# A change to a kernel

A Trainium2 kernel in raw Bass. Each change is traced through the code before it is run; then its result is given, and at the end why.

## The inputs

From the reference program:

~~~python
kernel_name = 'mk_adaln_d1_jaxref_r4_3fa73c'
~~~

The reference program's inputs, by name, type and shape:

~~~text
L0_attn_h_t: float32 [4, 1024, 256]
L0_attn_W_DQ: float32 [256, 32]
L0_attn_b_DQ: float32 [32]
L0_attn_W_UQ: float32 [32, 1024]
L0_attn_b_UQ: float32 [1024]
L0_attn_W_DKV: float32 [256, 32]
L0_attn_b_DKV: float32 [32]
L0_attn_W_UK: float32 [32, 1024]
L0_attn_b_UK: float32 [1024]
L0_attn_W_UV: float32 [32, 1024]
L0_attn_b_UV: float32 [1024]
L0_attn_W_QR: float32 [32, 256]
L0_attn_b_QR: float32 [256]
L0_attn_W_KR: float32 [256, 32]
L0_attn_b_KR: float32 [32]
L0_attn_W_O: float32 [1024, 256]
L0_attn_b_O: float32 [256]
L0_ffn_router_w: float32 [8, 256]
L0_ffn_w1: float32 [8, 256, 1024]
L0_ffn_b1: float32 [8, 1024]
L0_ffn_w2: float32 [8, 1024, 256]
L0_ffn_b2: float32 [8, 256]
L0_c: float32 [4, 256]
L0_wmod: float32 [256, 1536]
~~~

## The kernel

This version passes the check below. Parts that the changes do not touch are left out, as marked.

~~~python
from contextlib import ExitStack
import numpy as np
import concourse.bass as bass
from concourse import mybir
fp32 = mybir.dt.float32
fp16 = mybir.dt.float16
bf16 = mybir.dt.bfloat16
i32 = mybir.dt.int32
u32 = mybir.dt.uint32
ALU = mybir.AluOpType
ACT = mybir.ActivationFunctionType
AX = mybir.AxisListType
P = 128
B, S, D = 4, 1024, 256
H, DK, DC, DR = 8, 128, 32, 32
E, F = 8, 1024
N = B * S
CAP = -(-3 * N // (2 * E))
KD = D // P
ST = S // P
# ... lines 21 to 24 left out
HALF = 512
LR = DC + DR
QROWS = 3 * DC + 2
SCALE = float(DK + DR) ** -0.5
EPS = 1e-5
VC = 2 * DC + 1
# ... lines 31 to 33 left out
QRING = 3
def adaln_block(nc, h_t, W_DQ, b_DQ, W_UQ, b_UQ, W_DKV, b_DKV, W_UK, b_UK, W_UV, b_UV, W_QR, b_QR,
# ... lines 36 to 43 left out
    with ctx:
        def sem(name):
            return ctx.enter_context(nc.semaphore(name))
        def sb(scope, name, shape, dt=fp32):
            return scope.enter_context(nc.sbuf_tensor(name, shape, dt))
# ... lines 49 to 54 left out
        mod = sb(ctx, "mod", [P, B, 4, D])
# ... lines 56 to 75 left out
        KA = sb(inner, "KA", [P, N], fp16)
        KC = sb(inner, "KC", [P, B, HALF], fp16)
        KB = sb(inner, "KB", [LR + 1, N], fp16)
        CQ = sb(inner, "CQ", [QROWS, N], fp16)
        VV = sb(inner, "VV", [P, NT, VP], fp16)
# ... lines 81 to 97 left out
        silc = sb(one, "silc", [P, B, KD])
        silrep = sb(one, "silrep", [P, B, KD, P])
        bvrep = sb(one, "bvrep", [P, H, P])
        onesrow = sb(one, "onesrow", [1, P])
        shiftT = sb(one, "shiftT", [P, 4, B])
# ... lines 103 to 111 left out
        hT = sb(one, "hT", [P, KD, S])
        sign = sb(one, "sign", [P, 2, D])
        size = sb(one, "size", [P, 2, D])
        t_ps = [ps(one, f"t_ps{n}", [P, HALF]) for n in range(3)]
        k_ps = ps(one, "k_ps", [P, S])
        q_ps = ps(one, "q_ps", [P, S])
        v_ps = ps(one, "v_ps", [P, ST, P], fp16)
        x_in = [sem(f"x_in{b}") for b in range(B)]
        rows_in = sem("rows_in")
        shift_in = sem("shift_in")
        up_in = sem("up_in")
        latent_in = sem("latent_in")
        gates_in = sem("gates_in")
        wo_in = sem("wo_in")
        const_p = sem("const_p")
        turned_rows = sem("turned_rows")
        cols_done = sem("cols_done")
        silu_done = sem("silu_done")
        shift_ready = sem("shift_ready")
        shift_done = sem("shift_done")
        side_ready = sem("side_ready")
        side_done = sem("side_done")
        prep = sem("prep")
        gate_steps = sem("gate_steps")
        ln_v = sem("ln_v")
        ln_var = sem("ln_var")
        ln_rstd = sem("ln_rstd")
        ln_xn = sem("ln_xn")
        xT_ready = sem("xT_ready")
        hT_ready = sem("hT_ready")
        kq_ready = sem("kq_ready")
        hi_done = sem("hi_done")
# ... lines 144 to 149 stand in the diff
            def _(sp):
                def load(dst, src, sm):
                    sp.dma_start(dst, src).then_inc(sm, 16)
                def load_x(b):
                    load(xs[:, b * ST:(b + 1) * ST, :], x_tiles[:, b * ST:(b + 1) * ST, :], x_in[b])
                load(rows[0:64, :], b1.rearrange("e (f p) -> (e f) p", p=P), rows_in)
                load(rows[64:80, :], router_w.rearrange("e (k p) -> (e k) p", p=P), rows_in)
                load_x(0)
                wm_k = wmod.rearrange("(k p) n -> p k n", p=P)
                load(wm[:, :, 0:2 * D], wm_k[:, :, 0:2 * D], shift_in)
                for r in range(3):
                    load(uq[r * DC:(r + 1) * DC, :], W_UQ, up_in)
                    load(qr[r * DC:(r + 1) * DC, :, :], W_QR.rearrange("c (h r) -> c h r", r=DR), up_in)
                for r in range(2):
                    row = b_UQ.rearrange("(a n) -> a n", a=1)
                    load(uq[3 * DC + r:3 * DC + r + 1, :], row, up_in)
                    load(qr[3 * DC + r:3 * DC + r + 1, :, :], b_QR.rearrange("(a h r) -> a h r", a=1, r=DR), up_in)
                load(ukv[0:DC, :], W_UK, up_in)
                load(ukv[DC:2 * DC, :], W_UV, up_in)
                load_x(1)
                load(wo[:], W_O.rearrange("(h d) n -> d h n", d=DK), wo_in)
                load(bo[:], b_O.rearrange("(a n) -> a n", a=1), wo_in)
                load(wm[:, :, 2 * D:6 * D], wm_k[:, :, 2 * D:6 * D], gates_in)
                load_x(2)
# ... lines 174 to 180 left out
            def _(ac):
                def load(dst, src, sm):
                    ac.dma_start(dst, src).then_inc(sm, 16)
                load(rows[80:88, :], c.rearrange("b (k p) -> (b k) p", p=P), rows_in)
                load(rows[88:96, :], b_UV.rearrange("(h d) -> h d", d=DK), rows_in)
                for r in range(2):
                    load(wk[:, :, r * LR:r * LR + DC], W_DKV.rearrange("(k p) n -> p k n", p=P), latent_in)
                    load(wk[:, :, r * LR + DC:(r + 1) * LR], W_KR.rearrange("(k p) n -> p k n", p=P), latent_in)
                    load(bk[r * LR:r * LR + DC, :], b_DKV.rearrange("(p a) -> p a", a=1), latent_in)
                    load(bk[r * LR + DC:(r + 1) * LR, :], b_KR.rearrange("(p a) -> p a", a=1), latent_in)
# ... lines 191 to 193 left out
                ac.wait_ge(cols_done, 1)
                nc.scalar.activation(silc[:], cols[:, 80:88].rearrange("p (b k) -> p b k", k=KD),
                                     ACT.Silu).then_inc(silu_done, 1)
                def features(b):
                    if b == 0:
                        ac.wait_ge(shift_done, 2)
                    else:
                        ac.wait_ge(kq_ready, 2 * b)
                    for g in range(2):
                        for k in range(KD):
                            n = 4 * b + 2 * g + k
                            ac.wait_ge(xT_ready, n + 1)
                            nc.scalar.activation(hT[:, k, g * HALF:(g + 1) * HALF], t_ps[n % 2][:],
                                                 ACT.Identity, scale=shiftT[:, 2 + k, b:b + 1],
                                                 bias=shiftT[:, k, b:b + 1]).then_inc(hT_ready, 1)
                features(0)
                for b in range(B):
                    if b == 0:
                        ac.wait_ge(latent_in, 16 * 14)
                    ac.wait_ge(kq_ready, 2 * b + 1)
                    nc.scalar.activation(KA[:, b * S:(b + 1) * S], k_ps[:], ACT.Identity, bias=bk[:]).then_inc(hi_done, 1)
                    nc.scalar.activation(KC[LR:P, b, :], k_ps[LR:P, HALF:S], ACT.Identity, bias=bk[LR:P, :]).then_inc(hi_done, 1)
                    ac.wait_ge(kq_ready, 2 * b + 2)
                    nc.scalar.activation(CQ[0:3 * DC, b * S:(b + 1) * S], q_ps[0:3 * DC, :], ACT.Identity,
                                         bias=bq[:]).then_inc(hi_done, 1)
                    if b + 1 < B:
                        features(b + 1)
            @block.gpsimd
            def _(pool):
                nc.gpsimd.memset(ident[:], 0.0).then_inc(const_p, 1)
                nc.gpsimd.memset(ident16[:], 0.0).then_inc(const_p, 1)
                nc.gpsimd.memset(upto16[:], 1.0).then_inc(const_p, 1)
                pool.wait_ge(const_p, 3)
                for m in (ident, ident16):
                    nc.gpsimd.affine_select(out=m[:], in_=m[:], compare_op=ALU.not_equal, fill=1.0, base=0,
                                            pattern=[[-1, P]], channel_multiplier=1).then_inc(const_p, 1)
                nc.gpsimd.affine_select(out=upto16[:], in_=upto16[:], compare_op=ALU.is_ge, fill=0.0, base=0,
                                        pattern=[[1, P]], channel_multiplier=-1).then_inc(const_p, 1)
                nc.gpsimd.iota(iota_i[:, 0:E], pattern=[[-1, E]], base=E, channel_multiplier=0).then_inc(const_p, 1)
                nc.gpsimd.iota(iota_i[:, E:2 * E], pattern=[[CAP, E]], base=-1, channel_multiplier=0).then_inc(const_p, 1)
                nc.gpsimd.iota(iota_i[:, 2 * E:2 * E + 1], pattern=[[0, 1]], base=SLOTS, channel_multiplier=1).then_inc(const_p, 1)
                fills = ((ones16[:], 1.0), (onesrow[:], 1.0), (VV[:, :, 2 * DC:VP], 1.0),
                         (KB[LR:LR + 1, :], -1.0), (CQ[3 * DC:QROWS, :], 1.0))
                for n, (dst, value) in enumerate(fills):
                    pool.wait_ge(const_p, 9 + n)
# ... lines 239 to 247 stand in the diff
                nc.vector.memset(minus_half[:], -0.5).then_inc(const_v, 1)
                v.wait_ge(const_v, 2)
                nc.vector.memset(zeros[:].bitcast(i32)[:, :, D:D + 1], NOBODY).then_inc(const_v, 1)
                def spread(b):
                    v.wait_ge(x_in[b], 16)
                    for t in range(ST):
                        nc.vector.bn_stats(stats[:, t, :], xs[:, b * ST + t, :]).then_inc(ln_v, 1)
                    v.wait_ge(ln_v, b * (2 * ST) + ST)
                    for t in range(ST):
                        nc.vector.bn_aggr(mv[:, t, :], stats[:, t, :]).then_inc(ln_v, 1)
                    v.wait_ge(ln_v, (b + 1) * (2 * ST))
                    nc.vector.tensor_scalar(vare[:], mv[:, :, 1], EPS, None, ALU.add).then_inc(ln_var, 1)
                def normalise(b):
                    v.wait_ge(ln_rstd, b + 1)
                    if b:
                        v.wait_ge(xT_ready, 4 * b)
                    for t in range(ST):
                        nc.vector.tensor_scalar(xn[:, t, :], xs[:, b * ST + t, :], mv[:, t, 0:1],
                                                rstd[:, t:t + 1], ALU.subtract, ALU.mult).then_inc(ln_xn, 1)
                def side_out(n):
                    v.wait_ge(side_ready, n + 1)
                    bank = t_ps[2]
                    if n < 2:
# ... lines 271 to 274 left out
                    elif n == 3:
                        g_ps = bank[0:QROWS, 0:H * DC].rearrange("p (h c) -> p h c", h=H)
                        nc.vector.tensor_scalar(G[:, :, 0:DC], g_ps, SCALE, None, ALU.mult).then_inc(prep, 1)
                        nc.vector.tensor_scalar(G[:, :, LR:LR + DC], g_ps, SCALE, None, ALU.mult).then_inc(side_done, 1)
                        for r in range(2):
                            nc.vector.tensor_scalar(G[:, :, r * LR + DC:(r + 1) * LR], qr[:], SCALE, None, ALU.mult).then_inc(prep, 1)
# ... lines 281 to 284 left out
                        nc.vector.tensor_tensor(GQ[64:QROWS, :, :], G[64:QROWS, :, :], GQ[64:QROWS, :, :], ALU.subtract).then_inc(prep, 1)
# ... lines 286 to 291 left out
                    else:
# ... lines 293 to 295 left out
                        if half:
# ... lines 297 to 303 left out
                            nc.vector.scalar_tensor_tensor(g, sign[:], -1.0, g, ALU.add, ALU.mult).then_inc(gate_steps, 1)
                            nc.vector.tensor_scalar(mod[:, b, CB, :], mod[:, b, CB, :], 1.0, None, ALU.add).then_inc(gate_steps, 1)
# ... lines 306 to 311 left out
                nc.vector.tensor_copy(shiftT[:, 0:2, :], t_ps[1][:, 0:2 * B].rearrange("p (m b) -> p m b", b=B)).then_inc(shift_done, 1)
                nc.vector.tensor_scalar(shiftT[:, 2:4, :], t_ps[1][:, 2 * B:4 * B].rearrange("p (m b) -> p m b", b=B),
                                        1.0, None, ALU.add).then_inc(shift_done, 1)
# ... lines 315 to 317 left out
                nc.vector.tensor_copy(silrep[:], silc[:].unsqueeze(3).broadcast_to([P, B, KD, P])).then_inc(cols_done, 1)
# ... lines 319 to 322 left out
                for b in range(B):
                    side_out(4 * b)
                    side_out(4 * b + 1)
                    if b + 1 < B:
                        spread(b + 1)
                    side_out(4 * b + 2)
                    if b + 1 < B:
# ... lines 330 to 332 left out
                    v.wait_ge(hi_done, 3 * b + 2)
                    at = slice(b * S, (b + 1) * S)
                    nc.vector.scalar_tensor_tensor(KA[LR:P, at], k_ps[LR:P, :], bk[LR:P, :], KA[LR:P, at],
                                                   ALU.add, ALU.subtract).then_inc(lo_done, 1)
                    v.wait_ge(hi_done, 3 * b + 3)
                    nc.vector.scalar_tensor_tensor(CQ[DC:2 * DC, at], q_ps[DC:2 * DC, :], bq[DC:2 * DC, :],
                                                   CQ[DC:2 * DC, at], ALU.add, ALU.subtract).then_inc(lo_done, 1)
                    nc.vector.tensor_copy(KB[0:LR, at], KA[0:LR, at])
                    v.wait_ge(v_ready, b + 1)
                    for low in range(2):
                        nc.vector.tensor_copy(VV[:, b * ST:(b + 1) * ST, (1 - low) * DC:(2 - low) * DC],
                                              v_ps[:, :, low * LR:low * LR + DC]).then_inc(v_done, 1)
            @block.tensor
            def _(te):
                mm = nc.tensor.matmul
                def turn(b):
                    for g in range(2):
                        te.wait_ge(ln_xn, b * ST + 4 * g + 4)
                        for k in range(KD):
# ... lines 352 to 354 left out
                            for t in range(4):
                                last = nc.tensor.transpose(t_ps[n % 2][:, t * P:(t + 1) * P],
                                                           xn[:, 4 * g + t, k * P:(k + 1) * P], ident[:])
                            last.then_inc(xT_ready, 1)
                def latent(b, which):
# ... lines 360 to 366 left out
                    for g in range(2):
                        for k in range(KD):
                            last = mm(o[0:m, g * HALF:(g + 1) * HALF], w[:, k, :], hT[:, k, g * HALF:(g + 1) * HALF],
                                      start=k == 0, stop=k == KD - 1)
                    last.then_inc(kq_ready, 1)
                def values(b):
# ... lines 373 to 375 left out
                    for t in range(ST):
                        last = nc.tensor.transpose(v_ps[:, t, :], KA[:, b * S + t * P:b * S + (t + 1) * P], ident16[:])
                    last.then_inc(v_ready, 1)
                def side(n):
# ... lines 380 to 390 left out
                    if n < 2:
                        for h in range(4):
                            last = nc.tensor.transpose(bank[:, h * P:h * P + QROWS], uq[:, (4 * n + h) * DK:(4 * n + h + 1) * DK],
                                                       ident[0:QROWS, 0:QROWS])
                    elif n == 2:
                        for h in range(H):
                            last = nc.tensor.transpose(bank[:, h * 2 * DC:(h + 1) * 2 * DC], ukv[:, h * DK:(h + 1) * DK],
                                                       ident[0:2 * DC, 0:2 * DC])
                    elif n == 3:
                        for h in range(H):
                            last = mm(bank[0:QROWS, h * DC:(h + 1) * DC], uqT[:, h, 0:QROWS], ukvT[:, h, 0:DC], start=True, stop=True)
                    elif n < 6:
                        for h in range(4 * (n - 4), 4 * (n - 3)):
                            r = DC * (h % 4)
                            last = mm(bank[r:r + DC, 0:D], ukvT[:, h, DC:2 * DC], wo[:, h, :], start=True, stop=True)
                    elif n == 6:
                        for h in range(H):
                            mm(bank[:, 0:D], bvrep[:, h, :], wo[:, h, :], start=h == 0, stop=False)
                        last = mm(bank[:, 0:D], onesrow[:], bo[:], start=False, stop=True)
                    else:
                        b, half = (n - 7) // 2, (n - 7) % 2
                        for k in range(KD):
                            last = mm(bank[:], silrep[:, b, k, :], wm[:, k, (2 + 2 * half) * D:(4 + 2 * half) * D],
                                      start=k == 0, stop=k == KD - 1)
                    last.then_inc(side_ready, 1)
# ... lines 416 to 420 left out
                for m in range(4):
                    for k in range(KD):
                        last = mm(t_ps[1][:, m * B:(m + 1) * B], wm[:, k, m * P:(m + 1) * P], silc[:, :, k],
                                  start=k == 0, stop=k == KD - 1)
                last.then_inc(shift_ready, 1)
                te.wait_ge(shift_done, 2)
                for b in range(B):
                    turn(b)
                    if b:
                        values(b - 1)
                    side(4 * b)
                    side(4 * b + 1)
                    latent(b, 0)
                    side(4 * b + 2)
                    latent(b, 1)
                    if 4 * b + 3 < SIDE:
                        side(4 * b + 3)
                values(B - 1)
        one.close()
        two = inner
        latents = ExitStack()
        projb = latents.enter_context(nc.sbuf_tensor("projb", [P, B, KD, D], fp32, side="right"))
        o_n = latents.enter_context(nc.sbuf_tensor("o_n", [P, NT, D], fp32, side="right"))
        QA = sb(two, "QA", [P, QRING, S], fp16)
        QB = sb(two, "QB", [LR + 1, QRING, S], fp16)
        prob = sb(two, "prob", [P, ST, S])
        prob_top = prob[:].bitcast(bf16).rearrange("p k (s w) -> p k s w", w=2)[:, :, :, 1]
        prob_lo = sb(two, "prob_lo", [P, ST, S], fp16)
        part_max = sb(two, "part_max", [P, ST, 2])
# ... lines 450 to 455 stand in the diff
        side_ps = ps(two, "side_ps", [P, HALF])
        acc_ps = ps(two, "acc_ps", [P, ST, P])
        scores_ready = sem("scores_ready")
        exp_done = sem("exp_done")
        sub_pool = sem("sub_pool")
        sub_vector = sem("sub_vector")
# ... lines 462 to 467 stand in the diff
        max_done = sem("max_done")
        mrow_ready = sem("mrow_ready")
        mrow_done = sem("mrow_done")
        mrow_in = [sem(f"mrow_in{n}") for n in range(2)]
        raw_done = sem("raw_done")
        inverse = sem("inverse")
        summed = sem("summed")
        norm_done = sem("norm_done")
        scaled = sem("scaled")
        gbias_done = sem("gbias_done")
        biased = sem("biased")
        HEADS = B * H
        HALVES = (0, 1)
        AHEAD = 4
# ... lines 482 to 487 stand in the diff
            return [k for k in range(ST) if k not in by_vector(n)]
        pool_before = [sum(len(by_pool(m)) for m in range(n)) for n in range(HEADS)]
        vector_before = [sum(len(by_vector(m)) for m in range(n)) for n in range(HEADS)]
        def slots():
            for p in range(-3, HEADS):
                for k in range(ST):
                    yield p, k
        def scores_of(p, k):
            return (p, k + AHEAD) if k + AHEAD < ST else (p + 1, k + AHEAD - ST)
        def maxima_of(p, k):
            n, s = (p + 2, k - FIRST_MAX) if k >= FIRST_MAX else (p + 1, k - FIRST_MAX + ST)
            return n, (2 * s, 2 * s + 1)
        def is_head(n):
            return 0 <= n < HEADS
        with nc.Block() as block:
            @block.sync
            def _(sp):
                for n in range(HEADS):
                    sp.wait_ge(mrow_done, n + 1)
                    sp.dma_start(QB[LR:LR + 1, n % QRING, :].rearrange("a (t q) -> a t q", q=P),
                                 mrow[:, n % 2, :]).then_inc(mrow_in[n % 2], 16)
            @block.tensor
            def _(te):
                mm = nc.tensor.matmul
                def scores(n, k, f):
                    b = n // H
                    i = (n * ST + k) * 2 + f
                    if i >= 2:
                        te.wait_ge(exp_done, i - 1)
                    if k == 0:
                        te.wait_ge(qa_done, 2 * n + f + 1)
                        te.wait_ge(ql_done, 2 * n + f + 1)
                        te.wait_ge(mrow_in[n % 2], 16 * (n // 2 + 1))
                    at = slice(b * S + k * P, b * S + (k + 1) * P)
                    half = slice(f * HALF, (f + 1) * HALF)
                    mm(st_ps[i % 2][:], KA[:, at], QA[:, n % QRING, half], start=True, stop=False)
                    mm(st_ps[i % 2][:], KB[:, at], QB[:, n % QRING, half], start=False, stop=True).then_inc(scores_ready, 1)
                def maxima(n, q):
                    b = n // H
                    i = n * 16 + 2 * q
                    if i >= 2:
# ... lines 529 to 535 stand in the diff
                        te.wait_ge(ql_done, 2 * n + f + 1)
                def side_after_rows(n):
                    if n >= 0:
                        te.wait_ge(mrow_done, n + 1)
                def query(n, f):
                    b, h = n // H, n % H
                    if f == 0:
                        side_after_rows(n - 2)
                    else:
                        side_after_query(n, 0)
                    mm(side_ps[:], GQ[:, h, :], CQ[:, b * S + f * HALF:b * S + (f + 1) * HALF],
                       start=True, stop=True).then_inc(q_ready, 1)
                def max_rows(n):
                    side_after_query(n + 1, 1)
                    side_after_rows(n - 1)
                    te.wait_ge(max_done, n + 1)
                    mm(side_ps[0:ST, 0:P], mz[:], ident16[:], start=True, stop=True).then_inc(mrow_ready, 1)
                def values(n, k):
                    b = n // H
                    if k == 0 and n:
                        te.wait_ge(summed, n)
                        te.wait_ge(raw_done, n)
                    if k in by_vector(n):
                        te.wait_ge(sub_vector, vector_before[n] + by_vector(n).index(k) + 1)
                    else:
                        te.wait_ge(sub_pool, pool_before[n] + by_pool(n).index(k) + 1)
                    for q in range(ST):
                        for i, part in enumerate((prob_top, prob_lo)):
                            last = mm(acc_ps[:, q, 0:VC], part[:, k, q * P:(q + 1) * P], VV[:, b * ST + k, 0:VC],
                                      start=k == 0 and q % 4 == 0 and i == 0, stop=k == 7 and q % 4 == 3 and i == 1)
                    last.then_inc(pv_done, 1)
                for p, k in slots():
                    ns, ks = scores_of(p, k)
                    nm, items = maxima_of(p, k)
                    for f in HALVES:
                        if f == 1 and k == ROW_SLOT and is_head(p + 1):
                            max_rows(p + 1)
                        if is_head(ns):
                            scores(ns, ks, f)
                        if f == 0 and k == ST - 1 and is_head(p):
                            values(p, k)
                        if f == 0 and is_head(nm):
                            maxima(nm, items[0] // 2)
                    if k in QUERY_SLOTS and is_head(p + 3):
                        query(p + 3, QUERY_SLOTS.index(k))
                    if k < ST - 1 and is_head(p):
                        values(p, k)
            @block.scalar
            def _(ac):
                def exponential(n, k, f):
                    i = (n * ST + k) * 2 + f
                    ac.wait_ge(scores_ready, i + 1)
                    if n:
                        ac.wait_ge(pv_done, (n - 1) * ST + k + 1)
                    nc.scalar.activation(prob[:, k, f * HALF:(f + 1) * HALF], st_ps[i % 2][:], ACT.Exp).then_inc(exp_done, 1)
                def query(n, f):
                    ac.wait_ge(q_ready, 2 * n + f + 1)
                    nc.scalar.activation(QA[:, n % QRING, f * HALF:(f + 1) * HALF], side_ps[:], ACT.Copy).then_inc(qa_done, 1)
                def max_rows(n):
                    ac.wait_ge(mrow_ready, n + 1)
# ... lines 596 to 601 stand in the diff
                        ac.wait_ge(summed, n)
                        ac.wait_ge(inverse, n)
# ... lines 604 to 612 stand in the diff
                            out_of_psum(p)
                    if k in QUERY_SLOTS and is_head(p + 3):
                        query(p + 3, QUERY_SLOTS.index(k))
            @block.gpsimd
            def _(pool):
                def prepare(b):
                    nc.gpsimd.tensor_tensor(projb[:, b, :, :], proj[:],
                                            mod[:, b, GA, :].unsqueeze(1).broadcast_to([P, KD, D]), ALU.mult).then_inc(scaled, 1)
                    if b:
                        pool.wait_ge(biased, b)
                    nc.gpsimd.tensor_tensor(gbias[:], attn_bias[:], mod[:, b, GA, :], ALU.mult).then_inc(gbias_done, 1)
                    pool.wait_ge(gbias_done, b + 1)
                    nc.gpsimd.tensor_tensor(x1[:, b * ST:(b + 1) * ST, :], x1[:, b * ST:(b + 1) * ST, :],
                                            gbias[:].unsqueeze(1).broadcast_to([P, ST, D]), ALU.add).then_inc(biased, 1)
                def subtract(n, k):
                    pool.wait_ge(exp_done, (n * ST + k) * 2 + 2)
                    nc.gpsimd.tensor_tensor(prob_lo[:, k, :], prob[:, k, :], prob_top[:, k, :],
                                            ALU.subtract).then_inc(sub_pool, 1)
                def normalise(n):
                    b, h = n // H, n % H
                    pool.wait_ge(summed, n + 1)
                    pool.wait_ge(inverse, n + 1)
                    nc.gpsimd.tensor_tensor(o_n[:, b * ST:(b + 1) * ST, h * DC:(h + 1) * DC], both[:],
                                            rsum[:].unsqueeze(2).broadcast_to([P, ST, DC]), ALU.mult).then_inc(norm_done, 1)
                for b in range(B):
                    prepare(b)
                for p, k in slots():
                    n, kk = scores_of(p, k)
                    if is_head(n) and kk in by_pool(n):
                        subtract(n, kk)
                    if k == 0 and is_head(p - 1):
                        normalise(p - 1)
                normalise(HEADS - 1)
                pool.wait_ge(biased, B)
                pool.wait_ge(scaled, B)
            @block.vector
            def _(v):
                def maxima(n, item):
                    i = n * 16 + item
                    v.wait_ge(smax_ready, i // 2 + 1)
                    if item < 2 and n:
# ... lines 654 to 659 stand in the diff
                        v.wait_ge(mrow_ready, n)
                    nc.vector.tensor_reduce(mz[:], part_max[:], AX.X, ALU.max).then_inc(max_done, 1)
                def query_low(n, f):
                    v.wait_ge(qa_done, 2 * n + f + 1)
                    at = slice(f * HALF, (f + 1) * HALF)
                    nc.vector.tensor_tensor(QB[0:LR, n % QRING, at], side_ps[0:LR, :], QA[0:LR, n % QRING, at],
                                            ALU.subtract).then_inc(ql_done, 1)
                def subtract(n, k):
                    v.wait_ge(exp_done, (n * ST + k) * 2 + 2)
                    nc.vector.tensor_tensor(prob_lo[:, k, :], prob[:, k, :], prob_top[:, k, :],
                                            ALU.subtract).then_inc(sub_vector, 1)
                def add_halves(n):
                    v.wait_ge(pv_done, (n + 1) * ST)
                    v.wait_ge(raw_done, n + 1)
                    if n:
                        v.wait_ge(norm_done, n)
                    nc.vector.tensor_tensor(both[:], acc_ps[:, :, 0:DC], raw[:, :, 0:DC], ALU.add).then_inc(summed, 1)
                    nc.vector.reciprocal(rsum[:], raw[:, :, DC]).then_inc(inverse, 1)
# ... lines 678 to 688 stand in the diff
                    if is_head(ns) and ks in by_vector(ns):
                        subtract(ns, ks)
                    if k == 6 and is_head(p + 3):
                        query_low(p + 3, 0)
                    if k == 0 and is_head(p + 2):
                        query_low(p + 2, 1)
        inner.close()
        four = ExitStack()
        w1f = sb(four, "w1f", [P, KD, F])
        w2f = sb(four, "w2f", [P, FT, D])
        w1h = sb(four, "w1h", [P, 2, KD, F], fp16)
        w1l = sb(four, "w1l", [P, 2, KD, F], fp16)
        w2h = sb(four, "w2h", [P, 2, FT, D], fp16)
        w2l = sb(four, "w2l", [P, 2, FT, D], fp16)
        w1_e = w1.rearrange("e (k p) f -> e p k f", p=P)
        w2_e = w2.rearrange("e (f p) d -> e p f d", p=P)
        w1_in = sem("w1_in")
        w2_in = sem("w2_in")
        w1_high = sem("w1_high")
        w2_high = sem("w2_high")
        w1_low = sem("w1_low")
        w2_low = sem("w2_low")
        tokens_out = sem("tokens_out")
        gates_out = [sem(f"gates_out{n}") for n in range(2)]
# ... lines 713 to 739 left out
        a_ps = [ps(three, f"a_ps{n}", [P, HALF]) for n in range(2)]
# ... lines 741 to 761 left out
        NROUTE = 17
        R_BELOW, R_ONEHOT, R_TOTAL, R_GATE, R_SLOTS = 2, 5, 14, 16, 17
        GROUP = 4
# ... lines 765 to 772 left out
        with nc.Block() as block:
            @block.sync
            def _(sp):
                sp.dma_start(w1f[:], w1_e[0]).then_inc(w1_in, 16)
                sp.dma_start(w2f[:], w2_e[0]).then_inc(w2_in, 16)
                for b in range(B):
# ... lines 779 to 785 left out
                sp.wait_ge(weighted, B * ST)
                sp.dma_start(tbuf_tiles[:, (B - 1) * ST:B * ST, D:2 * D], gb_row[:, (B - 1) % 2, :, :]).then_inc(gates_out[(B - 1) % 2], 16)
# ... lines 788 to 792 left out
            def _(ac):
                def stage_heads(n):
                    ac.wait_ge(o_turned, n + 1)
                    if n >= 2:
                        ac.wait_ge(projected, n - 1)
                    nc.scalar.activation(stage[:, n % 2, :, :], oT_ps[n % 2][:], ACT.Copy).then_inc(staged, 1)
                def divide(n):
                    ac.wait_ge(rstd3_done, n // GROUP + 1)
                    ac.wait_ge(centred, n + 1)
                    nc.scalar.activation(hs[:, n, 0:D], hs[:, n, 0:D], ACT.Copy, scale=rstd3[:, n:n + 1]).then_inc(divided, 1)
                def take_turned(n):
                    ac.wait_ge(turned, n + 1)
                    if n >= 2:
                        ac.wait_ge(logits, n - 1)
                    nc.scalar.activation(hsT[:, n % 2, :, :], tr_ps[n % 2][:], ACT.Copy).then_inc(turned_out, 1)
                def exponentials(b):
                    ac.wait_ge(route, b * NROUTE + R_BELOW)
                    if b:
                        ac.wait_ge(route, (b - 1) * NROUTE + R_TOTAL)
                    nc.scalar.activation(ex[:], below[:], ACT.Exp).then_inc(exps3, 1)
                def weight(n):
                    b = n // ST
                    ac.wait_ge(route, b * NROUTE + R_GATE)
                    if b >= 2:
                        ac.wait_ge(gates_out[b % 2], 16)
                    nc.scalar.activation(gb_row[:, b % 2, n % ST, :], mod[:, b, GB, :], ACT.Copy,
                                         scale=gate_of[:, n:n + 1]).then_inc(weighted, 1)
# ... lines 820 to 832 left out
                ac.wait_ge(w1_in, 16)
                nc.scalar.activation(w1h[:, 0], w1f[:], ACT.Copy).then_inc(w1_high, 1)
                ac.wait_ge(w2_in, 16)
                nc.scalar.activation(w2h[:, 0], w2f[:], ACT.Copy).then_inc(w2_high, 1)
            @block.gpsimd
            def _(pool):
                def power(g):
                    at = slice(g * GROUP, (g + 1) * GROUP)
                    pool.wait_ge(var3_done, g + 1)
                    nc.gpsimd.tensor_tensor(rstd3[:, at], var3[:, at], minus_half[:, 0:GROUP], ALU.pow).then_inc(rstd3_done, 1)
                def modulate(n):
                    pool.wait_ge(divided, n + 1)
                    nc.gpsimd.tensor_tensor(hs[:, n, 0:D], hs[:, n, 0:D], mod[:, n // ST, SB_, :], ALU.add).then_inc(modulated, 1)
# ... lines 846 to 868 left out
            def _(v):
                V = nc.vector
                def residual(n):
                    v.wait_ge(projected, n + 1)
                    V.tensor_tensor(x1[:, n, :], a_ps[n % 2][:, 0:D], x1[:, n, :], ALU.add).then_inc(x1_done, 1)
# ... lines 874 to 879 left out
                def variances(g):
                    at = slice(g * GROUP, (g + 1) * GROUP)
                    v.wait_ge(mean3, (g + 1) * GROUP)
                    V.tensor_scalar(var3[:, at], mv3[:, at, 1], EPS, None, ALU.add).then_inc(var3_done, 1)
                def centre(n):
                    v.wait_ge(mean3, n + 1)
                    V.scalar_tensor_tensor(hs[:, n, 0:D], x1[:, n, :], mv3[:, n, 0:1], mod[:, n // ST, CB, :],
                                           ALU.subtract, ALU.mult).then_inc(centred, 1)
# ... lines 888 to 891 left out
                def choose(b):
                    lg_ps = lp_ps[b % 2][:, 0, :, :]
                    at = b * NROUTE
# ... lines 895 to 898 left out
                    v.wait_ge(route, at + 1)
                    V.tensor_tensor(below[:], lg_ps, wide(top[:]), ALU.subtract).then_inc(route, 1)
                    v.wait_ge(route, at + 2)
                    V.scalar_tensor_tensor(ranked[:], below[:], 0.0, rev_w, ALU.is_equal, ALU.mult).then_inc(route, 1)
                    v.wait_ge(route, at + 3)
# ... lines 904 to 906 left out
                    v.wait_ge(route, at + 4)
                    V.tensor_tensor(onehot[:], rev_w, wide(best[:]), ALU.is_equal).then_inc(route, 1)
                    v.wait_ge(route, at + 5)
                    V.tensor_tensor(ranked[:], first_w, onehot[:], ALU.mult).then_inc(route, 1)
                    v.wait_ge(route, at + 6)
                    V.tensor_reduce(start_of[:], ranked[:], AX.X, ALU.add).then_inc(route, 1)
                def place(b):
                    at = b * NROUTE + 7
# ... lines 915 to 917 left out
                    V.tensor_reduce(seen[:], onehot[:].rearrange("p t e -> p e t"), AX.X, ALU.add).then_inc(route, 1)
                    v.wait_ge(route, at + 1)
                    V.tensor_reduce(pos[:], picked[:], AX.X, ALU.add).then_inc(route, 1)
                    v.wait_ge(route, at + 2)
                    if b:
                        V.tensor_tensor(earlier[:], earlier[:], seen[:], ALU.add).then_inc(route, 1)
                    else:
                        V.tensor_copy(earlier[:], seen[:]).then_inc(route, 1)
                    v.wait_ge(route, at + 3)
                    V.tensor_scalar(kept[:], pos[:], float(CAP), None, ALU.is_le).then_inc(route, 1)
                    V.tensor_tensor(slot_f[:], pos[:], start_of[:], ALU.add).then_inc(route, 1)
                    v.wait_ge(exps3, b + 1)
                    V.tensor_reduce(total[:], ex[:], AX.X, ALU.add).then_inc(route, 1)
                    v.wait_ge(route, at + 6)
                    V.scalar_tensor_tensor(moved[:], slot_f[:], trash[:], kept[:], ALU.subtract, ALU.mult).then_inc(route, 1)
                    v.wait_ge(route, at + 7)
                    V.reciprocal(gate_of[:, tiles], total[:]).then_inc(route, 1)
                    v.wait_ge(route, at + 8)
                    V.tensor_scalar(to_slot[:, tiles], moved[:], trash[:], None, ALU.add).then_inc(route, 1)
# ... lines 937 to 951 left out
                V.tensor_tensor(w1l[:, 0], w1f[:], w1h[:, 0], ALU.subtract).then_inc(w1_low, 1)
                v.wait_ge(w2_high, 1)
                V.tensor_tensor(w2l[:, 0], w2f[:], w2h[:, 0], ALU.subtract).then_inc(w2_low, 1)
            @block.tensor
            def _(te):
                mm = nc.tensor.matmul
                def turn_heads(n):
                    if n >= 2:
                        te.wait_ge(staged, n - 1)
                    for k in range(KD):
                        last = nc.tensor.transpose(oT_ps[n % 2][:, k, :], o_n[:, n, k * P:(k + 1) * P], ident[:])
                    last.then_inc(o_turned, 1)
                def project(n):
# ... lines 965 to 967 left out
                    for a in range(KD):
                        last = mm(a_ps[n % 2][:, 0:D], stage[:, n % 2, a, :], projb[:, n // ST, a, :], start=a == 0, stop=a == KD - 1)
                    last.then_inc(projected, 1)
                def turn(n):
# ... lines 972 to 974 left out
                    for k in range(KD):
                        last = nc.tensor.transpose(tr_ps[n % 2][:, k, :], hs[:, n, k * P:(k + 1) * P], ident[:])
                    last.then_inc(turned, 1)
                def route_logits(n):
# ... lines 979 to 982 left out
                    for k in range(KD):
                        last = mm(lp_ps[b % 2][:, 0, t, :], hsT[:, n % 2, k, :], rwT[:, k, :], start=k == 0, stop=k == KD - 1)
                    last.then_inc(logits, 1)
                def positions(b):
# ... lines 987 to 989 left out
                    mm(flat, upto16[:], onehot[:].rearrange("p t e -> p (t e)"), start=True, stop=False)
                    if b:
                        mm(pos_ps, ones16[:], earlier[:].unsqueeze(1).broadcast_to([P, ST, E]), start=False, stop=False)
                    for t in range(ST - 1):
                        last = mm(pos_ps[:, t + 1:ST, :], ones16[:], onehot[:, t, :].unsqueeze(1).broadcast_to([P, ST - 1 - t, E]),
                                  start=False, stop=t == ST - 2)
                    last.then_inc(pos_ready, 1)
# ... lines 997 to 1020 left out
        NW = CAP // 2
        TURNS = KD * ET // 4
        xt_ps = [ps(four, f"xt_ps{n}", [P, HALF]) for n in range(2)]
        g_ps4 = [ps(four, f"g_ps{n}", [P, 2, HALF]) for n in range(2)]
        y_ps = [ps(four, f"y_ps{n}", [P, HALF]) for n in range(2)]
# ... lines 1026 to 1042 left out
        with nc.Block() as block:
# ... lines 1044 to 1072 left out
            def _(pool):
# ... lines 1074 to 1090 left out
                pool.wait_ge(tokens_out, 16 * 2 * B)
                for n in range(2):
                    pool.wait_ge(gates_out[n], 16 * B // 2)
# ... lines 1094 to 1100 left out
            def _(ac):
                def rows_high(e, r):
                    ac.wait_ge(xt_ready, TURNS * e + r + 1)
                    nc.scalar.activation(xh[:, e % 2, r * HALF:(r + 1) * HALF], xt_ps[(TURNS * e + r) % 2][:],
                                         ACT.Copy).then_inc(xh_done, 1)
                def gelu(e, f):
                    i = FT * e + f
                    ac.wait_ge(up_ready, i + 1)
                    if i >= 3:
                        ac.wait_ge(act_low, i - 2)
                        ac.wait_ge(act_high, i - 2)
                    nc.scalar.activation(act_f[:, i % 3, :].rearrange("p (n c) -> p n c", n=2), g_ps4[i % 2][:, :, 0:NW],
                                         ACT.Gelu, bias=b1T[:, e, f:f + 1]).then_inc(gelu_done, 1)
                def high(e, f):
                    i = FT * e + f
                    if e:
                        ac.wait_ge(y_ready, ET * e)
                    ac.wait_ge(gelu_done, i + 1)
                    nc.scalar.activation(act_h[:, f, :], act_f[:, i % 3, :], ACT.Copy).then_inc(act_high, 1)
                def up_weights_high(e):
                    ac.wait_ge(w1_in, 16 * (e + 1))
                    nc.scalar.activation(w1h[:, e % 2], w1f[:], ACT.Copy).then_inc(w1_high, 1)
                def down_weights_high(e):
                    ac.wait_ge(w2_in, 16 * (e + 1))
# ... lines 1125 to 1142 left out
            def _(v):
                V = nc.vector
                def rows_low(e, r):
                    at = slice(r * HALF, (r + 1) * HALF)
                    v.wait_ge(xh_done, TURNS * e + r + 1)
                    V.tensor_tensor(xl[:, e % 2, at], xt_ps[(TURNS * e + r) % 2][:], xh[:, e % 2, at],
                                    ALU.subtract).then_inc(xl_done, 1)
                def low(e, f):
                    i = FT * e + f
                    v.wait_ge(act_high, i + 1)
                    V.tensor_tensor(act_l[:, f, :], act_f[:, i % 3, :], act_h[:, f, :], ALU.subtract).then_inc(act_low, 1)
                def up_weights_low(e):
                    v.wait_ge(w1_high, e + 1)
                    V.tensor_tensor(w1l[:, e % 2], w1f[:], w1h[:, e % 2], ALU.subtract).then_inc(w1_low, 1)
                def down_weights_low(e):
                    v.wait_ge(w2_high, e + 1)
                    V.tensor_tensor(w2l[:, e % 2], w2f[:], w2h[:, e % 2], ALU.subtract).then_inc(w2_low, 1)
                def base(e, s):
# ... lines 1161 to 1166 left out
                    V.tensor_tensor(yo[:, s, :], y_ps[s % 2][:, 0:D], b2w[:, e % 2, :], ALU.add).then_inc(y_based, 1)
# ... lines 1168 to 1173 left out
                def whole(e, s):
                    i = ET * e + s
                    v.wait_ge(y_gated, i + 1)
                    V.tensor_tensor(yo[:, s, :], yo[:, s, :], tb[:, s, 0:D], ALU.add).then_inc(y_whole, 1)
# ... lines 1178 to 1196 left out
            def _(te):
                mm = nc.tensor.matmul
                def turn(e, r):
# ... lines 1200 to 1203 left out
                    for n in range(4 * r, 4 * r + 4):
                        k, s = n // ET, n % ET
                        last = nc.tensor.transpose(xt_ps[i % 2][:, (n % 4) * P:(n % 4 + 1) * P],
                                                   xb[:, e % XB, s, k * P:(k + 1) * P], ident[:])
                    last.then_inc(xt_ready, 1)
                def up(e, f):
# ... lines 1210 to 1215 left out
                    for w, x, c in ((w1h, xh, 0), (w1h, xl, 1), (w1l, xh, 2)):
                        for k in range(KD):
                            for n in range(2):
                                last = mm(g_ps4[i % 2][:, n, 0:NW], w[:, u, k, f * P:(f + 1) * P],
                                          x[:, u, k * CAP + n * NW:k * CAP + (n + 1) * NW],
                                          start=c == 0 and k == 0, stop=c == 2 and k == KD - 1)
                    last.then_inc(up_ready, 1)
                def down(e, s):
# ... lines 1224 to 1228 left out
                    for f in range(FT):
                        if s == 0:
                            te.wait_ge(act_low, FT * e + f + 1)
                        for x, w, c in ((act_h, w2h, 0), (act_h, w2l, 1), (act_l, w2h, 2)):
                            last = mm(y_ps[s % 2][:, 0:D], x[:, f, s * P:(s + 1) * P], w[:, u, f, :],
                                      start=c == 0 and f == 0, stop=c == 2 and f == FT - 1)
                    last.then_inc(y_ready, 1)
# ... lines 1236 to 1252 left out
def kernel(**inputs):
# ... lines 1254 to 1261 left out
    result = nc.dram_tensor("out_0", (B, S, D), fp32, kind="ExternalOutput").ap()
# ... lines 1263 to 1265 left out
~~~

## The check

Each version is built for the chip and then run in the instruction-level simulator with its race detector on. The run must end, and the outputs must be finite and agree with the reference within bounds. A version can fail by a data race, a semaphore race, a deadlock, NaN or inf, wrong values, a read of memory that it has not written, or a refusal by the build. The simulator fills memory that was never written with NaN and refuses most reads of bytes that still belong to an earlier tile.

## Change 1, to the kernel above

~~~diff
--- before.py
+++ after.py
@@ -144,6 +144,7 @@
         lo_done = sem("lo_done")
         v_ready = sem("v_ready")
         v_done = sem("v_done")
+        apart = sem("apart")
         SIDE = 7 + 2 * B
         with nc.Block() as block:
             @block.sync
@@ -239,9 +240,16 @@
                     nc.gpsimd.memset(dst, value).then_inc(const_p, 1)
                 pool.wait_ge(const_p, 14)
                 pool.wait_ge(const_v, 2)
+                def keys_apart(b):
+                    pool.wait_ge(hi_done, 3 * b + 1)
+                    nc.gpsimd.tensor_tensor(KC[0:LR, b, :], KA[0:LR, b * S:b * S + HALF], KA[0:LR, b * S + HALF:(b + 1) * S],
+                                            ALU.subtract).then_inc(apart, 1)
                 for b in range(B):
                     pool.wait_ge(ln_var, b + 1)
                     nc.gpsimd.tensor_tensor(rstd[:], vare[:], minus_half[:], ALU.pow).then_inc(ln_rstd, 1)
+                    if b:
+                        keys_apart(b - 1)
+                keys_apart(B - 1)
             @block.vector
             def _(v):
                 nc.vector.memset(zeros[:], 0.0).then_inc(const_v, 1)
@@ -450,6 +458,8 @@
         raw = sb(two, "raw", [P, ST, VC - DC])
         rsum = sb(two, "rsum", [P, ST])
         both = sb(two, "both", [P, ST, DC])
+        excess = sb(two, "excess", [P, HALF])
+        larger = sb(two, "larger", [P, HALF], bf16)
         gbias = sb(two, "gbias", [P, D])
         st_ps = [ps(two, f"st_ps{n}", [P, HALF]) for n in range(2)]
         x_ps = [ps(two, f"x_ps{n}", [P, HALF]) for n in range(3)]
@@ -462,6 +472,9 @@
         pv_done = sem("pv_done")
         smax_ready = sem("smax_ready")
         smax_done = sem("smax_done")
+        excess_done = sem("excess_done")
+        taken = sem("taken")
+        floored = sem("floored")
         q_ready = sem("q_ready")
         qa_done = sem("qa_done")
         ql_done = sem("ql_done")
@@ -482,6 +495,7 @@
         QUERY_SLOTS = (5, 7)
         FIRST_MAX = 0
         ROW_SLOT = 1
+        BY_EXCESS = (2, 5)
         def by_vector(n):
             return (5, 7) if n % 2 else (5,)
         def by_pool(n):
@@ -529,7 +543,10 @@
                         te.wait_ge(smax_done, i - 1)
                     te.wait_ge(qa_done, 2 * n + q // 4 + 1)
                     at = slice(q * P, (q + 1) * P)
-                    mm(x_ps[i % 3][:], QA[0:LR, n % QRING, at], KA[0:LR, b * S:b * S + HALF], start=True, stop=True)
+                    if q in BY_EXCESS:
+                        te.wait_ge(apart, b + 1)
+                    left = KC[0:LR, b, :] if q in BY_EXCESS else KA[0:LR, b * S:b * S + HALF]
+                    mm(x_ps[i % 3][:], QA[0:LR, n % QRING, at], left, start=True, stop=True)
                     mm(x_ps[(i + 1) % 3][:], QA[LR:P, n % QRING, at], KC[LR:P, b, :], start=True, stop=True).then_inc(smax_ready, 1)
                 def side_after_query(n, f):
                     if 0 <= n < HEADS:
@@ -596,6 +613,13 @@
                     if n >= 2:
                         ac.wait_ge(mrow_in[n % 2], 16 * (n // 2))
                     nc.scalar.activation(mrow[:, n % 2, :], side_ps[0:ST, 0:P], ACT.Copy).then_inc(mrow_done, 1)
+                def excess_of(n, q):
+                    i = n * 16 + 2 * q
+                    ac.wait_ge(smax_ready, i // 2 + 1)
+                    before = n * len(BY_EXCESS) + BY_EXCESS.index(q)
+                    if before:
+                        ac.wait_ge(taken, before)
+                    nc.scalar.activation(excess[:], x_ps[i % 3][:], ACT.Relu).then_inc(excess_done, 1)
                 def out_of_psum(n):
                     ac.wait_ge(pv_done, (n + 1) * ST)
                     if n:
@@ -604,9 +628,12 @@
                     nc.scalar.activation(raw[:], acc_ps[:, :, DC:VC], ACT.Copy).then_inc(raw_done, 1)
                 for p, k in slots():
                     n, kk = scores_of(p, k)
+                    nm, items = maxima_of(p, k)
                     for f in HALVES:
                         if is_head(n):
                             exponential(n, kk, f)
+                        if f == 0 and is_head(nm) and items[0] // 2 in BY_EXCESS:
+                            excess_of(nm, items[0] // 2)
                         if f == 0 and k == ROW_SLOT and is_head(p + 1):
                             max_rows(p + 1)
                         if f == 0 and k == ST - 1 and is_head(p):
@@ -654,6 +681,13 @@
                         v.wait_ge(max_done, n)
                     nc.vector.tensor_reduce(part_max[:, item // 2, item % 2:item % 2 + 1], x_ps[i % 3][:],
                                             AX.X, ALU.max).then_inc(smax_done, 1)
+                def larger_of(n, q):
+                    i = n * 16 + 2 * q
+                    v.wait_ge(excess_done, n * len(BY_EXCESS) + BY_EXCESS.index(q) + 1)
+                    if n:
+                        v.wait_ge(max_done, n)
+                    nc.vector.tensor_tensor_reduce(out=larger[:], in0=x_ps[(i + 1) % 3][:], in1=excess[:], op0=ALU.add, op1=ALU.max,
+                                                   scale=1.0, scalar=-3.0e38, accum_out=part_max[:, q, 0:1]).then_inc(smax_done, 2)
                 def whole_rows(n):
                     v.wait_ge(smax_done, (n + 1) * 16)
                     if n:
@@ -678,11 +712,15 @@
                 for p, k in slots():
                     nm, items = maxima_of(p, k)
                     if is_head(nm):
-                        maxima(nm, items[0])
+                        if items[0] // 2 in BY_EXCESS:
+                            larger_of(nm, items[0] // 2)
+                        else:
+                            maxima(nm, items[0])
                     if k == ST - 1 and is_head(p):
                         add_halves(p)
                     if is_head(nm):
-                        maxima(nm, items[1])
+                        if items[0] // 2 not in BY_EXCESS:
+                            maxima(nm, items[1])
                         if items[1] == 15:
                             whole_rows(nm)
                     ns, ks = scores_of(p, k - 1) if k else (-1, 0)
~~~

### Trace

1. The hunks, in order.
- Hunk 1 adds semaphore `apart`.
- Hunk 2 adds `keys_apart(b)` on GpSimd: waits `hi_done >= 3b+1`, writes `KC[0:LR, b, :]` from two halves of `KA[0:LR]`, increments `apart`. It is called for b-1 inside the loop and for B-1 after it.
- Hunk 3 adds SBUF `excess` [128, 512] fp32 and `larger` [128, 512] bf16.
- Hunk 4 adds semaphores `excess_done`, `taken`, `floored`.
- Hunk 5 adds `BY_EXCESS = (2, 5)`.
- Hunk 6: TensorE `maxima` waits on `apart` and takes `KC[0:LR, b, :]` as moving operand for q in (2, 5).
- Hunk 7 adds ScalarE `excess_of`: waits `smax_ready` and `taken`, Relu from `x_ps[i % 3]` into `excess`, increments `excess_done`.
- Hunk 8 calls `excess_of` in the ScalarE slot loop at f == 0.
- Hunk 9 adds VectorE `larger_of`: waits `excess_done` and `max_done`, reads `x_ps[(i + 1) % 3]` and `excess`, writes `larger` and `part_max[:, q, 0:1]`, increments `smax_done` by 2.
- Hunk 10 replaces both `maxima` calls by `larger_of` for q in (2, 5).

2. `keys_apart`, data. LR = 64. `KA[:, b*S:(b+1)*S]` is written by the ScalarE activation that is increment 3b+1 of `hi_done`, so `wait_ge(hi_done, 3 * b + 1)` covers the read. Could another writer touch the same bytes? VectorE rewrites `KA[LR:P, at]`, partitions 64-127, and only reads `KA[0:LR, at]`. ScalarE writes `KC[LR:P, b, :]`, partitions 64-127. The new write goes to partitions 0-63 of `KC`, which no printed line wrote before. All operands are SBUF fp16 starting at partition 0, which is legal for GpSimd.

3. `keys_apart`, progress. The GpSimd order is rstd(0), rstd(1), apart(0), rstd(2), apart(1), rstd(3), apart(2), apart(3).
- apart(0) needs `hi_done >= 1`, which needs `kq_ready >= 1` from latent(0, 0). That depends on rstd(0), already issued.
- rstd(1), in front of it, waits `ln_var >= 2` from `spread(1)`, a wait the passing code had already.
- rstd(2) now sits behind `hi_done >= 1`; rstd(3) sits behind `hi_done >= 4`, which needs latent(1, 0) and rstd(1) only.
- apart(3) needs `hi_done >= 10`; ScalarE reaches 12.

Each new wait with an rstd behind it points at work for an earlier batch, and apart(3) has no rstd behind it, so no cycle forms. `apart` ends at 4, and TensorE's `wait_ge(apart, b + 1)` asks for at most 4.

4. Who increments `taken`? The name occurs in the diff twice: `taken = sem("taken")` and `ac.wait_ge(taken, before)`. The natural producer is `larger_of`, the only reader of `excess`. Its instruction ends in `.then_inc(smax_done, 2)` and nothing follows it. The name is new, so the unchanged lines left out cannot increment it in this block. `taken` stays 0. `floored` is declared and never used, which has no effect.

5. ScalarE loop by hand. With FIRST_MAX = 0, `k >= FIRST_MAX` always holds, so `maxima_of(p, k)` returns head p+2 and items (2k, 2k+1), hence q = k.
- p = -3: nm = -1, no head.
- p = -2, k = 2: `excess_of(0, 2)`, i = 4, waits `smax_ready >= 3`, before = 0·2+0 = 0, so the `taken` wait is skipped. The Relu reads `x_ps[1]`; `excess_done` becomes 1.
- p = -2, k = 5: `excess_of(0, 5)`, i = 10, waits `smax_ready >= 6`, before = 1, so `ac.wait_ge(taken, 1)`.
- A middle trip, n = 16, q = 2, would wait `taken >= 32`; the last, n = 31, q = 5, would wait `taken >= 63`.

With `taken` at 0, the wait at (p, k) = (-2, 5) cannot pass and ScalarE stops there.

6. Is that wait reached, and what follows? TensorE runs `maxima(0, q)` for q = 0..3 with `qa_done >= 1` from query(0, 0), issued at slot (-3, 5). For q = 4, 5 it needs `qa_done >= 2`, from slot (-3, 7). `smax_done >= i - 1` is met trip by trip: q = 3 needs 5, and `larger_of(0, 2)` takes the count from 4 to 6. q = 5 needs 9, and q = 4's reduces take it to 10. So `smax_ready` reaches 6.

After the stall, VectorE's `larger_of(0, 5)` waits `excess_done >= 2` and the count stays 1. ScalarE's `query(1, 0)`, later in the same slot, never issues, so TensorE's `query(1, 1)` at slot (-2, 7) never gets its side-bank release. TensorE's `maxima(0, 6)` has i = 12 and needs `smax_done >= 11`, while the count is 10; it stops there. GpSimd waits on `exp_done` and SyncE on `mrow_done`, neither of which advances. All five queues are stuck.

7. Is there a race before the stall? The trip n = 0, q = 2 is the only full use of the new path.
- TensorE writes `x_ps[1]` (i = 4) and `x_ps[2]`; the second matmul increments `smax_ready`. The Trainium skill, "TensorE: Matmul & The Clock Gate", states that matmuls start and end in program order, so that increment covers both.
- ScalarE reads `x_ps[1]` after `smax_ready >= 3`. VectorE reads `x_ps[2]` after `excess_done >= 1`, which follows that wait. These are different banks.
- q = 3 (i = 6) writes `x_ps[0]` and `x_ps[1]` after `smax_done >= 5`. The count jumps from 4 to 6 only at `larger_of`, which follows the Relu, so `x_ps[1]` is free. `x_ps[0]` was last read by item 3, at count 4.
- q = 4 (i = 8) rewrites `x_ps[2]` after `smax_done >= 7`, past `larger_of`.

`excess` has one write and one read, ordered by `excess_done`. `larger` is written once before the stall. No unordered pair is met first.

8. Legality of `larger_of`. One tensor input is PSUM and one is SBUF; the Trainium skill, "PSUM — Partial Sum Buffer", allows at most one PSUM tensor input on VectorE, and that holds. `out` is bf16 SBUF, and the dtype of `part_max` is the default fp32 of `sb`. Whether the builder accepts this argument list, or an increment of 2 on an instruction with an accumulator output, the Trainium skill does not say.

9. Unwritten bytes. For q in (2, 5), `part_max[:, q, 1]` loses its writer, since `maxima(nm, items[1])` is skipped and `accum_out` covers column 0 only. `whole_rows` reduces all of `part_max`, so it would read columns never written under that name. Its first run waits `smax_done >= 16`, and the count stops at 10, so this read lies beyond the stall.

10. Space. The growth is 2048 + 1024 = 3072 bytes per partition. Several allocations are left out, so the total cannot be formed.

11. Weighing. The wait on `taken` has no increment, and it is reached on every schedule at head 0, q = 5. The unwritten `part_max` columns are a second fault but come later and are never reached. A build refusal of the new instruction or of space would come earlier, but no printed line shows one. The forecast is a deadlock, with ScalarE held at `ac.wait_ge(taken, 1)`.

Verdict before the run: it deadlocks (chance of passing: 2 in 100).

### Result

The version deadlocked.

~~~text
DeadlockException: Deadlock detected!
simulate(): machine quiescent with 21 timeline(s) still parked — deadlock:
  core 0 I-10358: parked on SemWait { wait: SyncWait { sync_type: semaphore, id: 135, ant_name: Some("exp_done"), wait_mode: sem_ge_imm, wait_value: Some(2), wait_reg: None }, receive_overhead_ns: 35 }
  core 0 I-10895: parked on SemWait { wait: SyncWait { sync_type: semaphore, id: 141, ant_name: Some("excess_done"), wait_mode: sem_ge_imm, wait_value: Some(2), wait_reg: None }, receive_overhead_ns: 11 }
  core 0 I-731: parked on SemWait { wait: SyncWait { sync_type: semaphore, id: 149, ant_name: Some("mrow_done"), wait_mode: sem_ge_imm, wait_value: Some(1), wait_reg: None }, receive_overhead_ns: 0 }
  core 0 I-826: parked on SemWait { wait: SyncWait { sync_type: semaphore, id: 140, ant_name: Some("smax_done"), wait_mode: sem_ge_imm, wait_value: Some(11), wait_reg: None }, receive_overhead_ns: 12 }
[cut]
~~~

## Trying a fix

Steps 4 to 6 found it: `excess_done` parked at 2 and `smax_done` at 11 fit ScalarE held at `taken` >= 1; its own line is likely cut. The wait needs a counter that moves: `smax_done`. Step 9's unwritten columns need a floor, guarded by `floored`.

~~~diff
--- before.py
+++ after.py
@@ -474,5 +474,4 @@
         smax_done = sem("smax_done")
         excess_done = sem("excess_done")
-        taken = sem("taken")
         floored = sem("floored")
         q_ready = sem("q_ready")
@@ -619,5 +618,5 @@
                     before = n * len(BY_EXCESS) + BY_EXCESS.index(q)
                     if before:
-                        ac.wait_ge(taken, before)
+                        ac.wait_ge(smax_done, i - 4)
                     nc.scalar.activation(excess[:], x_ps[i % 3][:], ACT.Relu).then_inc(excess_done, 1)
                 def out_of_psum(n):
@@ -689,6 +688,9 @@
                     nc.vector.tensor_tensor_reduce(out=larger[:], in0=x_ps[(i + 1) % 3][:], in1=excess[:], op0=ALU.add, op1=ALU.max,
                                                    scale=1.0, scalar=-3.0e38, accum_out=part_max[:, q, 0:1]).then_inc(smax_done, 2)
+                for q in BY_EXCESS:
+                    nc.vector.memset(part_max[:, q, 1:2], -3.0e38).then_inc(floored, 1)
                 def whole_rows(n):
                     v.wait_ge(smax_done, (n + 1) * 16)
+                    v.wait_ge(floored, len(BY_EXCESS))
                     if n:
                         v.wait_ge(mrow_ready, n)
~~~

At q = 5, `i - 4` is the count just after `larger_of(n, 2)`; at q = 2 it is 16n, past the previous head's q = 5. TensorE already requires `i - 1`, so no cycle is added. Two memsets fill column 1 before the first reduce and nobody overwrites it. The remaining risk is the numerical behaviour of the fp16 key differences and of the accumulator output over full heads, both unseen so far; passing is likely. Chance of passing: 85 in 100.

The patched version passed the check.

The run confirms that the waits now end and that the floored columns give results within bounds; neither repair was tested alone, and the patched version was not run on a chip. The patch cures both faults and keeps the change whole. By the code, deleting the `taken` wait would also have kept `excess` ordered, because the `smax_ready` that ScalarE waits for already follows TensorE's `smax_done >= i - 1`.

## Why change 1 failed

The rules come from the code: a wait needs an increment that reaches its value, and a reduce needs every column of its input written. Before the change no line waited on `taken`, and two `maxima` calls wrote both columns of each `part_max` row. A chip would hang too (not run); the Trainium skill, "Debugging Trainium Hangs", lists unsatisfiable semaphore waits as a cause of hangs.

The trace in hindsight. Step 4 decided it: `taken` is declared and waited on, never incremented. Steps 5 and 6 placed the stall, and both hold. The build accepted `larger_of` and the added space, settling the open questions of steps 8 and 10. The second fault of step 9, unwritten `part_max[:, q, 1]` for q in (2, 5), was not reached in the failing version. The patched version removes it with a memset of `part_max[:, q, 1:2]` to -3.0e38 for each such q and `v.wait_ge(floored, len(BY_EXCESS))` in `whole_rows`, the likely purpose of the unused `floored`.

To carry over. When a raw Bass change adds a semaphore, find a `then_inc` for every `wait_ge` on it and run the first trip where a conditional wait such as `if before:` becomes active. When a new path skips a former writer, check which columns of the later reduce's input lose theirs.
